# A change to a kernel

A Trainium2 kernel in raw Bass. Each change is traced through the code before it is run; then its result is given, and at the end why.

## The inputs

From the reference program:

~~~python
kernel_name = 'mk_adaln_d1_jaxref_r4_a0b2dc'
_drawn_inputs = setup_inputs
def setup_inputs(seed: int=0):
    np.random.seed(seed)
    _w = jnp.asarray
    def _L0_attn_setup():
        import jax, jax.numpy as jnp
        import numpy as np
        N_Q_HEAD = 32
        N_KV_HEAD = 8
        N_EMBD = 1024
        B, T = (2, 512)
        key = jax.random.key(seed)
        ks = jax.random.split(key, 5)
        s = 0.02
        return {'x': jax.random.normal(ks[0], (B, T, N_EMBD), dtype=jnp.float32), 'Wq': jax.random.normal(ks[1], (N_EMBD, N_EMBD), dtype=jnp.float32) * s, 'Wk': jax.random.normal(ks[2], (N_EMBD // (N_Q_HEAD // N_KV_HEAD), N_EMBD), dtype=jnp.float32) * s, 'Wv': jax.random.normal(ks[3], (N_EMBD // (N_Q_HEAD // N_KV_HEAD), N_EMBD), dtype=jnp.float32) * s, 'Wo': jax.random.normal(ks[4], (N_EMBD, N_EMBD), dtype=jnp.float32) * s, 'bo': jnp.zeros((N_EMBD,), dtype=jnp.float32)}
    _L0_attn_in = _L0_attn_setup()
    def _L0_ffn_setup():
        import jax, jax.numpy as jnp
        import numpy as np
        HIDDEN = 1024
        INTER = 2752
        def _ternary_quantize(w):
            scale = jnp.mean(jnp.abs(w))
            return jnp.clip(jnp.round(w / scale), -1.0, 1.0) * scale
        key = jax.random.key(seed)
        kx, kg, ku, kd = jax.random.split(key, 4)
        x = jax.random.normal(kx, (2, 512, HIDDEN), dtype=jnp.float32)
        w_gate = _ternary_quantize(jax.random.normal(kg, (INTER, HIDDEN), dtype=jnp.float32) * 0.02)
        w_up = _ternary_quantize(jax.random.normal(ku, (INTER, HIDDEN), dtype=jnp.float32) * 0.02)
        w_down = _ternary_quantize(jax.random.normal(kd, (HIDDEN, INTER), dtype=jnp.float32) * 0.02)
        return {'x': x, 'w_gate': w_gate, 'w_up': w_up, 'w_down': w_down}
    _L0_ffn_in = _L0_ffn_setup()
    _L0_c = _w((lambda *s: np.random.randn(*s).astype(np.float32) * 0.05)(1, 1024))
    _L0_wmod = _w((lambda *s: np.random.randn(*s).astype(np.float32) * 0.05)(1024, 6 * 1024) * 1024 ** (-0.5))
    _d = {'L0_attn_x': _L0_attn_in['x'], 'L0_attn_Wq': _L0_attn_in['Wq'], 'L0_attn_Wk': _L0_attn_in['Wk'], 'L0_attn_Wv': _L0_attn_in['Wv'], 'L0_attn_Wo': _L0_attn_in['Wo'], 'L0_attn_bo': _L0_attn_in['bo'], 'L0_ffn_w_gate': _L0_ffn_in['w_gate'], 'L0_ffn_w_up': _L0_ffn_in['w_up'], 'L0_ffn_w_down': _L0_ffn_in['w_down'], 'L0_c': _L0_c, 'L0_wmod': _L0_wmod}
    _x0 = _d['L0_attn_x']
    _d['L0_attn_x'] = jax.random.normal(jax.random.fold_in(jax.random.key(seed), 1), (1, 2048, 1024), dtype=_x0.dtype)
    del _x0
    return _d
def setup_inputs(seed=0):
    import zlib
    import numpy as np
    out = dict(_drawn_inputs(seed))
    spreads = {'L0_attn_bo': (0.0, 1.983)}
    factors = {'L0_attn_Wq': 8.0, 'L0_attn_Wk': 8.0, 'L0_attn_Wv': 8.0, 'L0_attn_Wo': 8.0}
    for name, (base, spread) in spreads.items():
        noise = np.random.default_rng([zlib.crc32(name.encode()), seed]).standard_normal(out[name].shape)
        drawn = base * np.exp(spread * noise) if base else spread * noise
        out[name] = jnp.asarray(drawn.astype(out[name].dtype))
    for name, factor in factors.items():
        out[name] = (out[name] * factor).astype(out[name].dtype)
    return out
~~~

## The kernel

This version passes the check below. Parts that the changes do not touch are left out, as marked.

~~~python
import concourse.bass as bass
from concourse import mybir
from contextlib import ExitStack
F32 = mybir.dt.float32
F32R = mybir.dt.float32r
I8 = mybir.dt.int8
ALU = mybir.AluOpType
ACT = mybir.ActivationFunctionType
AX = mybir.AxisListType
P = 128
T = 2048
D = 1024
FT = D // P
TT = T // P
NB = 512
QB = T // NB
HQ, HKV, DH = 32, 8, 32
GH = HQ // HKV
INTER = 2752
IT = -(-INTER // P)
LASTI = INTER - (IT - 1) * P
# ... lines 22 to 25 left out
HALF_W = FT * P
QW = D // 4
SHARED = max(6 * HALF_W, IT * QW)
# ... lines 29 to 38 left out
class Links:
    def __init__(self, eng, sem, per_round=0):
        self.eng, self.sem, self.per_round = eng, sem, per_round
# ... lines 42 to 45 left out
    def link(self, ins):
        self.n += 1
        ins.then_inc(self.sem, 1)
        self.eng.wait_ge(self.sem, self.base + self.n)
# ... lines 50 to 58 left out
def stage_modulation_and_qkv(nc, ctx, c, wmod, x, wq_t, wk_t, wv_t, mod_dram, q_dram, k_dram, v_dram, modT, ident):
# ... lines 60 to 63 left out
    BT = NB // P
# ... lines 65 to 68 left out
    with ExitStack() as st:
# ... lines 70 to 73 left out
        def sem(name):
            return st.enter_context(nc.semaphore("qkv_" + name))
# ... lines 76 to 90 left out
        rows = sb("mod_rows", [P, NB])
# ... lines 92 to 118 left out
        def _(sp):
# ... lines 120 to 128 left out
            for k in range(FT):
                load_wmod(k)
                if k in (0, 1, 5):
                    load_x((0, 1, 5).index(k))
            for t in range(3, TT):
                load_x(t)
                if t % BT == BT - 1 and t // BT >= 2:
                    g = t // BT - 1
                    sp.wait_ge(mod_rows, g + 1)
                    for j in ((0, 1), (2, 3))[g - 1]:
                        sp.dma_start(mod_dram[g * GW + j * NB:g * GW + (j + 1) * NB].rearrange("(a n) -> a n", a=1),
                                     rows[32 * j:32 * j + 1, :]).then_inc(row_stored, 16)
            sp.wait_ge(row_stored, 16 * 4)
        @block.gpsimd
        def _(pool):
# ... lines 144 to 153 left out
            for b in range(QB):
                for m in range(MT):
# ... lines 156 to 163 left out
                    if i is not None:
                        if i == 0:
                            pool.wait_ge(w_split, MW)
                        elif i == 1:
# ... lines 168 to 174 left out
        def _(act):
            def weights_hi(m):
                act.wait_ge(w_loaded[m % 2], 16 * (m // 2 + 1))
                nc.scalar.copy(w[0][:, m], wraw[m % 2]).then_inc(w_hi, 1)
# ... lines 179 to 189 left out
            def v_out(t):
# ... lines 191 to 193 left out
                nc.scalar.copy(vo[t % 2][:], vp[t % 2][:, 0:VW]).then_inc(v_evac, 1)
# ... lines 195 to 223 left out
        def _(v):
# ... lines 225 to 238 left out
            def split_tile(t):
                b, cols = t // BT, slice(t % BT * P, (t % BT + 1) * P)
# ... lines 241 to 243 left out
                nc.vector.tensor_copy(hT[b % 2][0][:, :, cols], aff[:]).then_inc(h_hi, 1)
                v.wait_ge(h_hi, t + 1)
                nc.vector.tensor_tensor(hT[b % 2][1][:, :, cols], aff[:], hT[b % 2][0][:, :, cols].bitcast(F32),
# ... lines 247 to 255 left out
            def mod_rows_out(g):
# ... lines 257 to 259 left out
                nc.vector.tensor_copy(rows[:], modp[:]).then_inc(mod_rows, 1)
            def mod_columns(g):
                v.wait_ge(mod_T, g + 1)
                cols = modT[:, g * 16:(g + 1) * 16].rearrange("p (j c) -> p c j", c=4)
                ins = nc.vector.tensor_copy(cols, modp[:].rearrange("p (c j r) -> p c j r", c=4, r=32)[:, :, :, 0])
# ... lines 265 to 274 left out
            for t in range(FT):
                last = nc.vector.tensor_scalar(crep[:, t, :], ones[:], cwork[:, 0, t:t + 1], None, ALU.mult)
            last.then_inc(crep_done, 1)
# ... lines 278 to 307 left out
        def _(pe):
            def modulation(g, k, buf, loaded):
                pe.wait_ge(*loaded)
                for j in range(4):
                    last = nc.tensor.matmul(modp[32 * j:32 * j + 32, :], crep[:, k, :], buf[:, j * NB:(j + 1) * NB],
                                            start=(k == 0), stop=(k == FT - 1))
                last.then_inc(mod_used, 1)
            def modulation_T(g):
                pe.wait_ge(mod_rows, g + 1)
                for k in range(NB // P):
                    ins = nc.tensor.transpose(modp[:, k * P:(k + 1) * P], rows[:, k * P:(k + 1) * P], ident[:])
# ... lines 319 to 339 left out
                    if b == 0:
                        pe.wait_ge(w_split, m + 1)
                    if cc >= QKB:
                        pe.wait_ge(qk_evac, cc - QKB + 1)
                    for k in range(FT):
                        for n, (a, z) in enumerate(TERMS):
                            ins = nc.tensor.matmul(qkp[cc % QKB][:], w[a][:, m, k, :], hT[b % 2][z][:, k, :],
                                                   start=(k == 0 and n == 0), stop=(k == FT - 1 and n == 2))
                    ins.then_inc(qk_acc, 1)
                    if b + 1 < QB and m < 2 * BT and m % 2 == 1:
                        transposes((b + 1) * BT + m // 2)
                    i = mod_place(b, m)
                    if i is not None:
                        if m == 0:
                            pe.wait_ge(mod_done, b)
                        modulation(b, m, wmod_12[i % 2], (wmod_loaded[i % 2], 16 * (i // 2 + 1)))
                    if mod_place(b, FT - 1) is not None and m == FT:
                        modulation_T(b)
                if b == 0:
                    pe.wait_ge(w_split, MW)
                for t in range(BT):
                    tt = b * BT + t
                    if tt >= 2:
                        pe.wait_ge(v_evac, tt - 1)
                    for k in range(FT):
                        for n, (a, z) in enumerate(TERMS):
                            ins = nc.tensor.matmul(vp[tt % 2][:, 0:VW].rearrange("p (m c) -> p m c", c=P),
                                                   hT[b % 2][z][:, k, t * P:(t + 1) * P], w[a][:, MT:MW, k, :],
                                                   start=(k == 0 and n == 0), stop=(k == FT - 1 and n == 2))
                    ins.then_inc(v_acc, 1)
def stage_attention(nc, ctx, q_dram, k_dram, v_dram, y_dram, ident, wo_t, wo_raw, wo_loaded):
    NU = HKV * QB
    SR = 3 * DH
    KT = T // P
    NTURN = GH * (NB // P) * (T // NB)
    NT1 = NTURN + 1
    NSM = 4
    TQ = 4
    NP, NS = 8, 4
# ... lines 379 to 385 stand in the diff
        def sb(name, shape, dt=F32):
            return st.enter_context(nc.sbuf_tensor("att_" + name, shape, dt))
        def pb(name, width=NB):
            return st.enter_context(nc.psum_tensor("att_" + name, [P, width], F32))
        def sem(name):
            return st.enter_context(nc.semaphore("att_" + name))
        ks = [sb(f"k_stack{i}", [SR + 2, T], F32R) for i in range(2)]
        qs = [sb(f"q_stack{i}", [SR + 2, GH, NB], F32R) for i in range(4)]
        vg = [sb(f"v_head{i}", [P, KT, DH]) for i in range(2)]
        pr = [sb(f"exp{i}", [P, GH * NB]) for i in range(NP)]
        ps = [sb(f"exp_pair{i}", [P, GH * NB]) for i in range(NS)]
        last_quad = sb("exp_last_quad", [P, GH * NB])
        ones = sb("ones", [P, DH])
        cmax = [sb(f"chunk_max{i}", [P, NTURN]) for i in range(2)]
        rmax = [sb(f"row_max{i}", [P, GH * NB // P]) for i in range(2)]
        mT = [sb(f"max_T_{n}", [GH * NB // P, P], F32R) for n in ("hi", "lo")]
        ysb = [sb(f"y_raw{i}", [P, NB]) for i in range(2)]
        den = [sb(f"den{i}", [P, NB]) for i in range(2)]
        rden = [sb(f"rden{i}", [P, NB]) for i in range(2)]
        yo = [sb(f"y_out{i}", [P, NB]) for i in range(2)]
        stp = [pb(f"scores_T{i}") for i in range(2)]
        smp = [pb(f"scores{i}") for i in range(NSM)]
        yp, dp = pb("y_acc"), pb("den_acc")
        q_loaded, k_loaded, v_loaded = [sem(f"q_loaded{i}") for i in range(4)], sem("k_loaded"), sem("v_loaded")
        st_ready, exp_done = sem("scoresT_ready"), sem("exp_done")
        sm_ready, sm_done = sem("scores_ready"), sem("scores_consumed")
        mT_hi, mT_done, m_stored = sem("max_T_hi"), sem("max_T_done"), sem("max_rows_stored")
        pv_done, pair_done, den_done = sem("pv_done"), sem("pair_done"), sem("den_done")
        quad_done, last_quad_done = sem("quad_done"), sem("last_quad_done")
        y_copied, den_copied, y_done, y_stored = sem("y_copied"), sem("den_copied"), sem("y_done"), sem("y_stored")
        const_done = sem("consts_done")
        rmax_done, rden_done = sem("row_max_done"), sem("rden_done")
        block = st.enter_context(nc.Block())
        BODY = 2 * QB
        LOOPS = (NU - 1) // BODY
        def turns(k):
            if k + LEAD < KT:
                return 1, range(PER * (k + LEAD), PER * (k + LEAD + 1))
            return 2, range(PER * (k + LEAD - KT), PER * (k + LEAD - KT + 1))
        def units(eng, unit):
            unit(0, 0, 0)
            with eng.Fori(0, LOOPS) as it:
# ... lines 428 to 431 left out
        def is_first(u):
            return isinstance(u, int) and u == 0
        def nth_turn(u, q):
            return q if is_first(u) else u * NT1 + (q if q >= TQ else q - 1)
        def nth_transpose(u):
            return u * NT1 + (NTURN if beyond(u, 1) else NT1 + TQ - 1)
        def turn_buffer(u, c, q):
            return smp[nth_turn(u if is_first(u) else BODY + c, q) % NSM]
        def transpose_buffer(u, c):
            return smp[nth_transpose(u if beyond(u, 1) else c) % NSM][0:GH * NB // P, 0:P]
        def beyond(u, n):
            return isinstance(u, int) and u + n >= NU
        @block.sync
        def _(sp):
# ... lines 446 to 474 left out
            def unit(u, c, g):
                if not beyond(u, 3):
                    if not is_first(u):
# ... lines 478 to 485 left out
                if not is_first(u):
# ... lines 487 to 491 left out
        def _(pool):
            def unit(u, c, g):
                for j in range(PAIRS):
# ... lines 495 to 497 left out
                    elif j == 2 and not is_first(u):
# ... lines 499 to 501 left out
                    if j % 2 == 1 and j < PAIRS - 1:
                        pool.wait_ge(pair_done, NP // 2 + j + 1 + u * PAIRS)
                        first = ps[(j - 1) % NS]
                        nc.gpsimd.tensor_tensor(first[:], first[:], ps[j % NS][:], ALU.add).then_inc(quad_done, 1)
# ... lines 506 to 508 left out
        def _(act):
            def copy_y(u, c):
                act.wait_ge(pv_done, NP + KT + u * KT)
                act.wait_ge(y_done, u + 1)
                nc.scalar.copy(ysb[c % 2][:], yp[:]).then_inc(y_copied, 1)
            def copy_den(u, c):
                act.wait_ge(den_done, 2 + QUADS + u * QUADS)
                nc.scalar.copy(den[c % 2][:], dp[:]).then_inc(den_copied, 1)
            def unit(u, c, g):
                for k in range(KT):
# ... lines 519 to 525 left out
                    if k == 0 and not is_first(u):
                        copy_y(u - 1, c - 1)
                    if k == 7 and not is_first(u):
# ... lines 529 to 534 left out
        def _(v):
# ... lines 536 to 549 left out
            def recip(u, c, n):
                cols = slice(n * NB // RP, (n + 1) * NB // RP)
                v.wait_ge(den_copied, u + 1)
                nc.vector.reciprocal(rden[c % 2][:, cols], den[c % 2][:, cols]).then_inc(rden_done, 1)
            def last_quad_part(u, n):
                cols = slice(n * NB, (n + 1) * NB)
                v.wait_ge(pair_done, NP // 2 + PAIRS + u * PAIRS)
                v.wait_ge(den_done, 2 + u * QUADS)
                ins = nc.vector.tensor_tensor(last_quad[:, cols], ps[(PAIRS - 2) % NS][:, cols],
                                              ps[(PAIRS - 1) % NS][:, cols], ALU.add)
# ... lines 560 to 566 left out
            def unit(u, c, g):
                for k in range(KT):
                    n, ahead = turns(k)
                    for i, q in enumerate(ahead):
# ... lines 571 to 574 left out
                        if i == 0 and not is_first(u):
# ... lines 576 to 579 left out
                        if i == 2 and k == KT - 1 and not is_first(u):
# ... lines 581 to 583 left out
                if not is_first(u):
# ... lines 585 to 605 left out
        def _(pe):
# ... lines 607 to 625 left out
            def by_v(u, c, g, k):
                pe.wait_ge(exp_done, 2 + GH * (k + 1) + u * (GH * KT))
                if k == 0:
                    pe.wait_ge(y_copied, u)
                    if c % QB == 0:
                        pe.wait_ge(v_loaded, 16 + g * 16)
                for h in range(GH):
                    ins = nc.tensor.matmul(yp[h * DH:(h + 1) * DH, :], vg[c // QB % 2][:, k, :],
                                           pr[k % NP][:, h * NB:(h + 1) * NB], start=(k == 0), stop=(k == KT - 1))
                ins.then_inc(pv_done, 1)
            def denominators(u, i):
                if i < QUADS - 1:
                    pe.wait_ge(quad_done, i + 1 + u * (QUADS - 1))
                    quad = ps[2 * i % NS]
                else:
                    pe.wait_ge(last_quad_done, u + 1)
                    quad = last_quad
                if i == 0:
                    pe.wait_ge(den_copied, u)
                for h in range(GH):
                    ins = nc.tensor.matmul(dp[h * DH:(h + 1) * DH, :], ones[:], quad[:, h * NB:(h + 1) * NB],
                                           start=(i == 0), stop=(i == QUADS - 1))
                ins.then_inc(den_done, 1)
            def unit(u, c, g):
                for k in range(KT):
                    n, ahead = turns(k)
                    ahead = [] if beyond(u, n) else list(ahead)
                    def ahead_turn():
                        for q in ahead[:1]:
                            turn(u + n, (c + n) % BODY, g + (c % QB + n) // QB, q)
                        del ahead[:1]
                    if k == 0:
                        pe.wait_ge(m_stored, 32 + u * 32)
                    scores_t(u, c, k, 0)
                    if k == TSTEP and not beyond(u, 1):
                        transpose_max(u + 1, (c + 1) % BODY)
                    ahead_turn()
                    scores_t(u, c, k, 1)
                    if k > 0:
# ... lines 665 to 679 stand in the diff
            for q in range(NTURN):
                turn(0, 0, 0, q)
            for q in range(PER * LEAD):
                if q == TQ:
                    transpose_max(0, 0)
                turn(1, 1, 0, q)
            units(pe, unit)
            by_v(NU - 1, (NU - 1) % BODY, HKV - 1, KT - 1)
            for i in (QUADS - 2, QUADS - 1):
                denominators(NU - 1, i)
def stage_out_projection(nc, ctx, x, y_dram, bo, mod_dram, x1_dram, wo_raw, h2_hi, h2lo_dram, modT, ident,
                         wo_loaded, wg_t, wu_t, shared, h2_lo0, gu_loaded, lo0_loaded):
    with ExitStack() as st:
        def sb(name, shape, dt=F32):
            return st.enter_context(nc.sbuf_tensor("wo_" + name, shape, dt))
        def pb(name, width=2 * NB):
            return st.enter_context(nc.psum_tensor("wo_" + name, [P, width], F32))
        def sem(name):
            return st.enter_context(nc.semaphore("wo_" + name))
        w = [sb(f"wo_{n}", [P, FT, D], F32R) for n in ("hi", "lo")]
        yraw, y2, y4 = ([shared[n][:, i * HALF_W:(i + 1) * HALF_W].rearrange("p (k t) -> p k t", t=P) for i in (j, j + 1)]
                        for n, j in ((0, 0), (1, 2), (1, 4)))
        ysp = [y2, y4]
        xt = [sb(f"x1_tile{i}", [P, D]) for i in range(2)]
        xn = sb("x1_norm", [P, D])
        work = sb("gated", [P, D])
        gate, bias = sb("gate_a", [P, D]), sb("bo_rows", [P, D])
        stats, mv, s = sb("ln2_stats", [P, 12]), sb("ln2_mv", [P, 2]), sb("ln2_s", [P, 8])
        aff = sb("h2_affine", [P, FT, P])
        lo = [sb(f"h2_lo{i}", [P, FT, P], F32R) for i in range(2)]
        acc = [pb(f"wo_acc{i}") for i in range(2)]
        tr = pb("h2_T")
        w_hi, w_split = sem("wo_hi"), sem("wo_split")
        g_loaded, y_loaded, x_loaded = (
            sem("gate_loaded"), [sem(f"y_loaded{i}") for i in range(2)], [sem(f"x_loaded{i}") for i in range(2)])
        y_hi, y_split, acc_done, x1_done, x1_stored = (
            sem("y_hi"), sem("y_split"), sem("acc_done"), sem("x1_done"), sem("x1_stored"))
        var_done, root_done, xn_done, tr_done, aff_done = (
            sem("var_done"), sem("root_done"), sem("xn_done"), sem("tr_done"), sem("aff_done"))
# ... lines 719 to 726 left out
        BT = NB // P
        def tiles(eng, tile):
            for t in range(2):
                tile(t, t, 0, t)
            with eng.Fori(0, (MID - 2) // 2) as i:
# ... lines 732 to 775 left out
        def _(act):
            def hi_of_y(t, j, h):
                act.wait_ge(y_loaded[j], h * 16 + 16)
                nc.scalar.copy(ysp[j][0], yraw[j]).then_inc(y_hi, 1)
            act.wait_ge(wo_loaded, 16 * FT)
            for k in range(FT):
                nc.scalar.copy(w[0][:, k, :], wo_raw[:, k, :]).then_inc(w_hi, 1)
# ... lines 783 to 799 left out
        def _(v):
# ... lines 801 to 815 left out
            def split(t, j):
                v.wait_ge(aff_done, t + 1)
                v.wait_ge(lo_stored, t * 16)
                for half in range(2):
                    fs = slice(half * FT // 2, (half + 1) * FT // 2)
# ... lines 821 to 848 left out
        def _(pe):
            def project(t, j):
                pe.wait_ge(y_split, t + 1)
                for half in range(2):
                    for k in range(FT):
                        if half == 0 and isinstance(t, int) and t == 0:
# ... lines 855 to 866 left out
                pe.wait_ge(aff_done, t)
                for f in range(FT):
                    ins = nc.tensor.transpose(tr[:, f * P:(f + 1) * P], xn[:, f * P:(f + 1) * P], ident[:])
                ins.then_inc(tr_done, 1)
            project(0, 0)
            tiles(pe, tile)
def gate_of(nc, ln, gate, work):
    ln.link(nc.vector.tensor_scalar(work[:], gate[:], -1.0, 0.25, ALU.mult, ALU.max))
    ln.link(nc.vector.tensor_tensor(work[:], work[:], gate[:], ALU.max))
    ln.link(nc.vector.tensor_scalar(gate[:], gate[:], 0.0, 2.0, ALU.is_ge, ALU.mult))
    ln.link(nc.vector.tensor_scalar_add(gate[:], gate[:], -1.0))
    ln.link(nc.vector.tensor_tensor(gate[:], gate[:], work[:], ALU.mult))
def trunc_tail(nc, v, ln, out, rnd, mag, sgn, tmp):
    ln.link(nc.vector.tensor_tensor(tmp, rnd, mag, ALU.is_gt))
    ln.link(nc.vector.tensor_tensor(rnd, rnd, tmp, ALU.subtract))
    return nc.vector.tensor_tensor(out, rnd, sgn, ALU.mult)
def load_gate_up(sp, raw, wg_t, wu_t, first, loaded):
    for n, wt in enumerate((wg_t, wu_t)):
        sp.dma_start(raw[:, n * HALF_W:(n + 1) * HALF_W].rearrange("p (k c) -> p k c", c=P),
                     wt.rearrange("(k p) n -> p k n", p=P)[:, :, bass.ds(first, P)]).then_inc(loaded, 16)
def stage_gate_up(nc, ctx, wg_t, wu_t, h2_hi, h2_lo0, h2lo_dram, inter_dram, shared,
                  gu_loaded, lo0_loaded, wd_t, down_loaded):
    with ExitStack() as st:
        def sb(name, shape, dt=F32):
            return st.enter_context(nc.sbuf_tensor("gu_" + name, shape, dt))
        def pb(name):
            return st.enter_context(nc.psum_tensor("gu_" + name, [P, NB], F32))
        def sem(name):
            return st.enter_context(nc.semaphore("gu_" + name))
        h2_lo = [h2_lo0] + [sb(f"h2_lo{b}", [P, FT, NB], F32R) for b in range(1, QB)]
        wraw = [shared[0], sb("w_raw1", [P, 2 * HALF_W])]
        w = [[shared[1][:, n * 2 * HALF_W:(n + 1) * 2 * HALF_W] for n in (1, 2)],
             [sb(f"w_{n}1", [P, 2 * HALF_W], F32R) for n in ("hi", "lo")]]
        sig = sb("sigmoid", [P, NB])
        val, mag, sgn, rnd = sb("value", [P, NB]), sb("magnitude", [P, NB]), sb("sign", [P, NB]), sb("rounded", [P, NB])
        out = [sb(f"inter{i}", [P, NB], I8) for i in range(2)]
        gp, up = [pb(f"gate_acc{i}") for i in range(2)], [pb(f"up_acc{i}") for i in range(2)]
        h_loaded = [lo0_loaded] + [sem(f"h2lo_loaded{b}") for b in range(1, QB)]
        w_loaded, w_hi, w_split = [gu_loaded, sem("w_loaded1")], sem("w_hi"), sem("w_split")
# ... lines 906 to 912 stand in the diff
        def tiles(eng, tile):
            with eng.Fori(0, (IT - 2) // 2) as it:
                for j in range(2):
# ... lines 916 to 921 stand in the diff
                first = INTER - P if isinstance(i, int) and i == IT - 1 else i * P
                load_gate_up(sp, wraw[j], wg_t, wu_t, first, w_loaded[j])
            for b in range(1, QB):
                for t in range(TT // QB):
                    sp.dma_start(h2_lo[b][:, :, t * P:(t + 1) * P].bitcast(F32),
                                 h2lo_dram[b * (TT // QB) + t].bitcast(F32)).then_inc(h_loaded[b], 16)
                if b == 1:
                    load_w(1, 1)
            with sp.Fori(0, (IT - 4) // 2) as it:
                for j in range(2):
                    sp.wait_ge(w_split, it * 2 + (j + 1))
                    load_w(it * 2 + (j + 2), j)
            for i in range(IT - 2, IT):
                sp.wait_ge(w_split, i - 1)
# ... lines 936 to 951 stand in the diff
                act.wait_ge(w_loaded[j], h * 32 + 32)
                for n in range(2):
                    cols = slice(n * HALF_W, (n + 1) * HALF_W)
                    nc.scalar.copy(w[j][0][:, cols], wraw[j][:, cols]).then_inc(w_hi, 1)
            def tile(i, j, h, last):
                for n in range(QB):
                    act.wait_ge(g_acc, n + 1 + i * QB)
                    act.wait_ge(val_done, n + 2 + i * QB)
                    nc.scalar.activation(sig[:], gp[n % 2][:], ACT.Sigmoid, scale=1.0 / 128.0).then_inc(sig_done, 1)
                    act.wait_ge(val_done, n + 3 + i * QB)
                    nc.scalar.activation(mag[:], val[:], ACT.Abs)
                    nc.scalar.activation(sgn[:], val[:], ACT.Sign).then_inc(parts_done, 1)
                    if n == 1 and not last:
                        act.wait_ge(u_acc, 1 + i * QB)
                        weights_hi(1 - j, h + j)
            weights_hi(0, 0)
            tiles(act, tile)
        @block.vector
        def _(v):
            ln = Links(v, dve)
            def weights_lo(i, j):
                for n in range(2):
                    cols = slice(n * HALF_W, (n + 1) * HALF_W)
                    v.wait_ge(w_hi, i * 2 + (n + 1))
                    ins = nc.vector.tensor_tensor(w[j][1][:, cols], wraw[j][:, cols], w[j][0][:, cols].bitcast(F32),
                                                  ALU.subtract)
                    ins.then_inc(gate_split if n == 0 else w_split, 1)
            def tile(i, j, h, last):
                for n in range(QB):
                    ln.base, ln.n = i * (QB * LINKS) + n * LINKS, 0
                    v.wait_ge(sig_done, n + 1 + i * QB)
                    v.wait_ge(out_done, n + 1 + i * QB)
                    ln.link(nc.vector.scalar_tensor_tensor(out=rnd[:], in0=gp[n % 2][:], scalar=1.0 / 128.0,
                                                           in1=sig[:], op0=ALU.mult, op1=ALU.mult))
                    v.wait_ge(u_acc, n + 2 + i * QB)
                    ln.link(nc.vector.tensor_tensor(rnd[:], up[n % 2][:], rnd[:], ALU.mult))
# ... lines 988 to 994 stand in the diff
                        weights_lo(i + 1, 1 - j)
            v.sem_inc(val_done, 2)
            v.sem_inc(out_done, 1)
            v.sem_inc(u_acc, 1)
            weights_lo(0, 0)
            tiles(v, tile)
        @block.tensor
        def _(pe):
            def tile(i, j, h, last):
                pe.wait_ge(gate_split, i + 1)
                for n in range(QB):
                    pe.wait_ge(val_done, n + 1 + i * QB)
                    pe.wait_ge(h_loaded[n], 16 * TT // QB)
                    for m, (bank, done) in enumerate(((gp, g_acc), (up, u_acc))):
                        if m == 1 and n == 0:
                            pe.wait_ge(w_split, i + 1)
                        for k in range(FT):
                            h2 = h2_hi[k * 2 // FT][:, k % (FT // 2), n * NB:(n + 1) * NB], h2_lo[n][:, k, :]
                            for q, (a, z) in enumerate(TERMS):
                                ins = nc.tensor.matmul(bank[n % 2][:], w[j][a][:, m * HALF_W + k * P:m * HALF_W + (k + 1) * P],
                                                       h2[z],
                                                       start=(k == 0 and q == 0), stop=(k == FT - 1 and q == 2))
                        ins.then_inc(done, 1)
            tiles(pe, tile)
def load_down(sp, raw, wd_t, q, loaded):
    raw = raw[:, 0:IT * QW].rearrange("p (k n) -> p k n", n=QW)
    cols = slice(q * QW, (q + 1) * QW)
    sp.dma_start(raw[:, 0:IT - 1, :], wd_t[0:(IT - 1) * P, cols].rearrange("(k p) n -> p k n", p=P)).then_inc(loaded, 16)
    sp.dma_start(raw[0:LASTI, IT - 1, :], wd_t[(IT - 1) * P:INTER, cols]).then_inc(loaded, 16)
def stage_down(nc, ctx, wd_t, mod_dram, x1_dram, inter_dram, out, shared_raw, lhs_room, down_loaded):
    NQ = D // QW
    with ExitStack() as st:
        def sb(name, shape, dt=F32):
            return st.enter_context(nc.sbuf_tensor("dn_" + name, shape, dt))
        def sem(name):
            return st.enter_context(nc.semaphore("dn_" + name))
        inter = sb("inter_all", [P, IT, T], I8)
        wraw = shared_raw[:, 0:IT * QW].rearrange("p (k n) -> p k n", n=QW)
        w = [[sb(f"wd_{n}{i}", [P, IT, QW], F32R) for n in ("hi", "lo")] for i in range(2)]
        room = lhs_room[:].rearrange("p k t -> p (k t)")
        lhs = [room[:, i * IT * P:(i + 1) * IT * P].rearrange("p (k t) -> p k t", t=P) for i in range(2)]
        gate = sb("gate_b", [P, D])
        gwork = sb("gate_work", [P, D])
        x1t = [sb(f"x1_part{i}", [P, QW]) for i in range(2)]
        ot = [sb(f"out_part{i}", [P, QW]) for i in range(2)]
        raw, val, mag, sgn, rnd = (sb(n, [P, QW]) for n in ("down", "value", "magnitude", "sign", "rounded"))
        acc = [st.enter_context(nc.psum_tensor(f"down_acc{i}", [P, NB], F32)) for i in range(2)]
        i_loaded, w_loaded, w_hi, w_split, g_loaded = (
            [sem(f"inter_loaded{b}") for b in range(QB)], down_loaded, sem("wd_hi"), sem("wd_split"), sem("gateb_loaded"))
# ... lines 1044 to 1053 stand in the diff
            for q in range(NQ):
                if before:
                    before(q)
                first = 2 if q == 0 else 0
                for t in range(first):
                    step(t, t, t, 0, q)
                with eng.Fori(0, (TT - 2 - first) // 2) as i:
                    for j in range(2):
                        step(i * 2 + (q * TT + j + first), i * 2 + (j + first), j, i + (q * TT + first) // 2, q)
                for t in range(TT - 2, TT):
                    step(q * TT + t, t, t % 2, (q * TT + t) // 2, q)
        @block.sync
# ... lines 1066 to 1072 stand in the diff
                    sp.wait_ge(w_split, len(PARTS) + q)
                    load_down(sp, shared_raw, wd_t, q + 1, w_loaded)
            def load_x1(t, j, q):
                sp.dma_start(x1t[j][:], x1_dram[bass.ds(t * P, P), q * QW:(q + 1) * QW]).then_inc(x_loaded[j], 16)
            load_x1(0, 0, 0)
            load_x1(1, 1, 0)
            def step(s, t, j, h, q):
                sp.wait_ge(o_done, s + 2)
                sp.dma_start(out[0, bass.ds(t * P, P), q * QW:(q + 1) * QW], ot[j][:]).then_inc(o_stored, 16)
                if not isinstance(t, int) or t + 2 < TT:
                    load_x1(t + 2, j, q)
                elif q + 1 < NQ:
                    load_x1(t + 2 - TT, j, q + 1)
            steps(sp, step, before)
            sp.wait_ge(o_stored, 16 + 16 * NQ * TT)
        @block.gpsimd
        def _(pool):
            pool.dma_start(gate[:], mod_dram[5 * D:6 * D].rearrange("(a d) -> a d", a=1).broadcast_to([P, D])
                           ).then_inc(g_loaded, 16)
            for q in range(1, NQ):
                pool.wait_ge(w_loaded, 32 * (q + 1))
                if q >= 2:
                    pool.wait_ge(acc_done, 2 + TT * (q - 1))
                for rows, ks in ((slice(0, P), full), (slice(0, LASTI), slice(IT - 1, IT))):
                    ins = nc.gpsimd.tensor_copy(w[q % 2][0][rows, ks], wraw[rows, ks])
                ins.then_inc(w_hi, 1)
                pool.wait_ge(w_hi, len(PARTS) + q)
                for rows, ks in ((slice(0, P), full), (slice(0, LASTI), slice(IT - 1, IT))):
                    ins = nc.gpsimd.tensor_tensor(w[q % 2][1][rows, ks], wraw[rows, ks],
                                                  w[q % 2][0][rows, ks].bitcast(F32), ALU.subtract)
                ins.then_inc(w_split, 1)
        @block.scalar
        def _(act):
            def tile_of_inter(s, t, j):
                act.wait_ge(acc_done, s + 1)
# ... lines 1108 to 1113 stand in the diff
                    tile_of_inter(s + 1, 0, 1 - j)
                act.wait_ge(acc_done, s + 3)
                act.wait_ge(val_done, s + 1)
                nc.scalar.mul(raw[:], acc[j][:, 0:QW], 128.0).then_inc(raw_done, 1)
                act.wait_ge(val_done, s + 2)
                nc.scalar.activation(mag[:], val[:], ACT.Abs)
                nc.scalar.activation(sgn[:], val[:], ACT.Sign).then_inc(parts_done, 1)
            act.wait_ge(w_loaded, 32)
# ... lines 1122 to 1131 stand in the diff
            ln = Links(v, dve)
            v.sem_inc(acc_done, 2)
            v.sem_inc(raw_done, 2)
            v.sem_inc(val_done, 1)
            v.sem_inc(o_done, 1)
            v.sem_inc(o_stored, 16)
            for n, (rows, ks) in enumerate(PARTS):
                v.wait_ge(w_hi, n + 1)
                nc.vector.tensor_tensor(w[0][1][rows, ks], wraw[rows, ks], w[0][0][rows, ks].bitcast(F32),
                                        ALU.subtract).then_inc(w_split, 1)
            v.wait_ge(g_loaded, 16)
            gate_of(nc, ln, gate, gwork)
            setup = ln.n
            def step(s, t, j, h, q):
                ln.base, ln.n = s * LINKS + setup, 0
                v.wait_ge(raw_done, s + 3)
                nc.vector.tensor_scalar(val[:], raw[:], 127.0, -128.0, ALU.min, ALU.max).then_inc(val_done, 1)
                v.wait_ge(parts_done, s + 1)
                v.wait_ge(o_done, s + 1)
                ln.link(nc.vector.tensor_scalar(rnd[:], mag[:], RNE, -RNE, ALU.add, ALU.add))
                ln.link(trunc_tail(nc, v, ln, rnd[:], rnd[:], mag[:], sgn[:], val[:]))
                ln.link(nc.vector.tensor_tensor(rnd[:], rnd[:], gate[:, q * QW:(q + 1) * QW], ALU.mult))
                v.wait_ge(x_loaded[j], h * 16 + 16)
                v.wait_ge(o_stored, s * 16 + 16)
                nc.vector.tensor_tensor(ot[j][:], x1t[j][:], rnd[:], ALU.add).then_inc(o_done, 1)
            steps(v, step)
# ... lines 1158 to 1166 stand in the diff
                    rows = slice(0, LASTI if k == IT - 1 else P)
                    for n in range(2):
                        ins = nc.tensor.matmul(acc[j][:, 0:QW], lhs[j][rows, k, :], w[q % 2][n][rows, k, :],
                                               start=(k == 0 and n == 0), stop=(k == IT - 1 and n == 1))
                ins.then_inc(acc_done, 1)
            steps(pe, step, before=lambda q: q and pe.wait_ge(w_split, len(PARTS) + q))
def build(nc, x, wq_t, wk_t, wv_t, wo_t, bo, wg_t, wu_t, wd_t, c, wmod, out):
    mod_dram = nc.dram_tensor("mod_scratch", [6 * D], F32).ap()
    q_dram = nc.dram_tensor("q_scratch", [2, HQ * DH, T], F32).ap()
    k_dram = nc.dram_tensor("k_scratch", [2, HKV * DH, T], F32).ap()
    v_dram = nc.dram_tensor("v_scratch", [T, HKV * DH], F32).ap()
    y_dram = nc.dram_tensor("y_scratch", [HQ * DH, T], F32).ap()
    x1_dram = nc.dram_tensor("x1_scratch", [T, D], F32).ap()
    h2lo_dram = nc.dram_tensor("h2lo_scratch", [TT, P, FT, P], F32).ap()
    inter_dram = nc.dram_tensor("inter_scratch", [IT, P, T], I8).ap()
    with ExitStack() as ctx:
        modT = ctx.enter_context(nc.sbuf_tensor("mod_cols", [P, 48], F32))
        ident = ctx.enter_context(nc.sbuf_tensor("ident", [P, P], F32))
        stage_modulation_and_qkv(nc, ctx, c, wmod, x, wq_t, wk_t, wv_t, mod_dram, q_dram, k_dram, v_dram, modT, ident)
        wo_raw, h2_hi0 = overlay(nc, ctx, ("wo_raw", [P, FT, D], F32), ("h2_hi0", [P, FT // 2, T], F32R))
        wo_loaded = ctx.enter_context(nc.semaphore("wo_preloads"))
        stage_attention(nc, ctx, q_dram, k_dram, v_dram, y_dram, ident, wo_t, wo_raw, wo_loaded)
        shared = overlay(nc, ctx, ("shared_raw", [P, SHARED], F32), ("shared_split", [P, SHARED], F32R))
        gu_loaded = ctx.enter_context(nc.semaphore("gate_up_w_preloads"))
        lo0_loaded = ctx.enter_context(nc.semaphore("h2lo_preloads"))
        down_loaded = ctx.enter_context(nc.semaphore("down_preloads"))
        with nc.sbuf_tensor("h2_hi1", [P, FT // 2, T], F32R) as h2_hi1, nc.sbuf_tensor("h2_lo0", [P, FT, NB], F32R) as h2_lo0:
            h2_hi = [h2_hi0, h2_hi1]
            stage_out_projection(nc, ctx, x, y_dram, bo, mod_dram, x1_dram, wo_raw, h2_hi, h2lo_dram, modT, ident,
                                 wo_loaded, wg_t, wu_t, shared, h2_lo0, gu_loaded, lo0_loaded)
            stage_gate_up(nc, ctx, wg_t, wu_t, h2_hi, h2_lo0, h2lo_dram, inter_dram, shared,
                          gu_loaded, lo0_loaded, wd_t, down_loaded)
        stage_down(nc, ctx, wd_t, mod_dram, x1_dram, inter_dram, out, shared[0], h2_hi0, down_loaded)
def kernel(**inputs):
    import numpy as np
    import concourse.bacc as bacc
    from concourse.bass_utils import run_bass_kernel_spmd
    def by_tiles(w):
        w = np.asarray(w)
# ... lines 1206 to 1226 left out
~~~

## The check

Each version is built for the chip and then run in the instruction-level simulator with its race detector on. The run must end, and the outputs must be finite and agree with the reference within bounds. A version can fail by a data race, a semaphore race, a deadlock, NaN or inf, wrong values, a read of memory that it has not written, or a refusal by the build. The simulator fills memory that was never written with NaN and refuses most reads of bytes that still belong to an earlier tile.

## Change 1, to the kernel above

~~~diff
--- before.py
+++ after.py
@@ -379,7 +379,7 @@
     PAIRS, QUADS = KT // 2, KT // 4
     RP = 8
     TSTEP = 14
-    DEN_AHEAD, DEN_LATE = (10, 13), (1, 8)
+    DEN_AHEAD, DEN_LATE = (9, 12), (0, 7)
     PER = NTURN // KT
     LEAD = KT - TSTEP + 1
     with ExitStack() as st:
@@ -665,15 +665,15 @@
                         by_v(u, c, g, k - 1)
                     elif not is_first(u):
                         by_v(u - 1, (c - 1) % BODY, g, KT - 1)
-                    if k in DEN_AHEAD:
-                        denominators(u, DEN_AHEAD.index(k))
-                    if k in DEN_LATE and not is_first(u):
-                        denominators(u - 1, 2 + DEN_LATE.index(k))
                     scores_t(u, c, k, 2)
                     ahead_turn()
                     scores_t(u, c, k, 3)
                     ahead_turn()
                     ahead_turn()
+                    if k in DEN_AHEAD:
+                        denominators(u, DEN_AHEAD.index(k))
+                    if k in DEN_LATE and not is_first(u):
+                        denominators(u - 1, 2 + DEN_LATE.index(k))
             pe.sem_inc(pv_done, NP)
             pe.sem_inc(den_done, 2)
             pe.wait_ge(const_done, 1)
@@ -906,7 +906,7 @@
         g_acc, u_acc, sig_done, val_done, parts_done, out_done, out_stored = (
             sem("gate_acc_done"), sem("up_acc_done"), sem("sigmoid_done"), sem("value_done"), sem("abs_sign_done"),
             sem("inter_done"), sem("inter_stored"))
-        gate_split = sem("gate_w_split")
+        gate_split, last_stored = sem("gate_w_split"), sem("last_inter_stored")
         dve = sem("gu_dve_links")
         LINKS = 5
         block = st.enter_context(nc.Block())
@@ -916,6 +916,12 @@
                     tile(it * 2 + j, j, it, False)
             for i in range(IT - 2, IT):
                 tile(i, i % 2, i // 2, i == IT - 1)
+        def store_inter(eng, i, last):
+            rows = slice(P - LASTI, P) if last else slice(0, P)
+            for n in range(QB):
+                eng.wait_ge(out_done, n + 2 + i * QB)
+                eng.dma_start(inter_dram[i, 0:LASTI if last else P, n * NB:(n + 1) * NB], out[n % 2][rows, :]
+                              ).then_inc(last_stored if last else out_stored, 16)
         @block.sync
         def _(sp):
             def load_w(i, j):
@@ -936,16 +942,15 @@
                 load_w(i, i % 2)
             sp.wait_ge(u_acc, 1 + QB * (IT - 1))
             load_down(sp, shared[0], wd_t, 0, down_loaded)
+            store_inter(sp, IT - 1, True)
+            sp.wait_ge(last_stored, 16 * QB)
         @block.gpsimd
         def _(pool):
             def tile(i, j, h, last):
-                rows = slice(P - LASTI, P) if last else slice(0, P)
-                for n in range(QB):
-                    pool.wait_ge(out_done, n + 2 + i * QB)
-                    pool.dma_start(inter_dram[i, 0:LASTI if last else P, n * NB:(n + 1) * NB], out[n % 2][rows, :]
-                                   ).then_inc(out_stored, 16)
+                if not last:
+                    store_inter(pool, i, False)
             tiles(pool, tile)
-            pool.wait_ge(out_stored, 16 * QB * IT)
+            pool.wait_ge(out_stored, 16 * QB * (IT - 1))
         @block.scalar
         def _(act):
             def weights_hi(j, h):
@@ -988,7 +993,9 @@
                     nc.vector.tensor_scalar(val[:], rnd[:], 127.0, -128.0, ALU.min, ALU.max).then_inc(val_done, 1)
                     v.wait_ge(parts_done, n + 1 + i * QB)
                     ln.link(nc.vector.tensor_scalar(rnd[:], mag[:], RNE, -RNE, ALU.add, ALU.add))
-                    if n:
+                    if n and last:
+                        v.wait_ge(last_stored, n * 16)
+                    elif n:
                         v.wait_ge(out_stored, n * 16 + i * (QB * 16))
                     trunc_tail(nc, v, ln, out[n % 2][:], rnd[:], mag[:], sgn[:], val[:]).then_inc(out_done, 1)
                     if n == 1 and not last:
@@ -1044,10 +1051,12 @@
         lhs_done, acc_done, raw_done, val_done, parts_done, o_done, o_stored, x_loaded = (
             sem("inter_tile_done"), sem("down_acc_done"), sem("down_copied"), sem("down_clipped"), sem("down_abs_sign"),
             sem("out_done"), sem("out_stored"), [sem(f"x1_loaded{i}") for i in range(2)])
+        early_loaded, early_done = sem("early_inter_loaded"), sem("early_inter_tiles_done")
         dve = sem("down_dve_links")
         LINKS = 5
         full = slice(0, IT - 1)
         PARTS = [(slice(0, P), slice(k, min(k + 4, IT - 1))) for k in range(0, IT - 1, 4)]
+        EARLY, LATE = slice(0, IT // 2), slice(IT // 2, IT - 1)
         PARTS.append((slice(0, LASTI), slice(IT - 1, IT)))
         block = st.enter_context(nc.Block())
         def steps(eng, step, before=None):
@@ -1066,7 +1075,10 @@
         def _(sp):
             for b in range(QB):
                 cols = slice(b * NB, (b + 1) * NB)
-                sp.dma_start(inter[:, full, cols], inter_dram[full, :, cols].rearrange("k p t -> p k t")).then_inc(i_loaded[b], 16)
+                if b == 0:
+                    sp.dma_start(inter[:, EARLY, cols], inter_dram[EARLY, :, cols].rearrange("k p t -> p k t")).then_inc(early_loaded, 16)
+                rest = LATE if b == 0 else full
+                sp.dma_start(inter[:, rest, cols], inter_dram[rest, :, cols].rearrange("k p t -> p k t")).then_inc(i_loaded[b], 16)
                 sp.dma_start(inter[0:LASTI, IT - 1, cols], inter_dram[IT - 1, 0:LASTI, cols]).then_inc(i_loaded[b], 16)
             def before(q):
                 if q + 1 < NQ:
@@ -1108,6 +1120,9 @@
                 nc.scalar.copy(lhs[j][:, full, :], inter[:, full, bass.ds(t * P, P)])
                 nc.scalar.copy(lhs[j][0:LASTI, IT - 1, :], inter[0:LASTI, IT - 1, bass.ds(t * P, P)]).then_inc(lhs_done, 1)
             def step(s, t, j, h, q):
+                if isinstance(s, int) and s == 1:
+                    for b in range(1, QB):
+                        act.wait_ge(i_loaded[b], 32)
                 if not isinstance(t, int) or t + 1 < TT:
                     tile_of_inter(s + 1, t + 1, 1 - j)
                 elif q + 1 < NQ:
@@ -1122,10 +1137,12 @@
             for n, (rows, ks) in enumerate(PARTS):
                 nc.scalar.copy(w[0][0][rows, ks], wraw[rows, ks]).then_inc(w_hi, 1)
                 if n == 2:
+                    act.wait_ge(early_loaded, 16)
+                    nc.scalar.copy(lhs[0][:, EARLY, :], inter[:, EARLY, 0:P]).then_inc(early_done, 1)
+                if n == 3:
                     act.wait_ge(i_loaded[0], 32)
-                    tile_of_inter(0, 0, 0)
-            for b in range(1, QB):
-                act.wait_ge(i_loaded[b], 32)
+                    nc.scalar.copy(lhs[0][:, LATE, :], inter[:, LATE, 0:P])
+                    nc.scalar.copy(lhs[0][0:LASTI, IT - 1, :], inter[0:LASTI, IT - 1, 0:P]).then_inc(lhs_done, 1)
             steps(act, step)
         @block.vector
         def _(v):
@@ -1158,9 +1175,15 @@
         @block.tensor
         def _(pe):
             def step(s, t, j, h, q):
-                pe.wait_ge(lhs_done, s + 1)
+                first = isinstance(s, int) and s == 0
+                if first:
+                    pe.wait_ge(early_done, 1)
+                else:
+                    pe.wait_ge(lhs_done, s + 1)
                 pe.wait_ge(raw_done, s + 1)
                 for k in range(IT):
+                    if first and k == EARLY.stop:
+                        pe.wait_ge(lhs_done, 1)
                     if isinstance(s, int) and s == 0:
                         part = k // 4 if k < IT - 1 else len(PARTS) - 1
                         pe.wait_ge(w_split, part + 1)
~~~

### Trace

1. The hunks in order.
 - a. `DEN_AHEAD, DEN_LATE` go from (10,13),(1,8) to (9,12),(0,7).
 - b. In the attention PE unit, the `denominators` calls move from between `scores_t` 1 and 2 to the end of step k. This touches bank `dp`, tiles `ps`, `last_quad`, `ones`, and semaphores `den_done`, `quad_done`, `last_quad_done`, `den_copied`.
 - c. New semaphore `last_stored` in the gate/up stage.
 - d. `store_inter` helper, with `out[n % 2]` as source and `inter_dram` as destination.
 - e. Sync stores the last tile and waits 16*QB; gpsimd stores only the other tiles and waits 16*QB*(IT-1).
 - f. Vector: the wait before writing `out` in the last tile becomes `last_stored`.
 - g. Down stage: `early_loaded`, `early_done`, and slices `EARLY`, `LATE`.
 - h. Sync splits the first `inter` load.
 - i. Scalar: waits for blocks 1 to 3 move into step 1, and the first `lhs` tile is copied in parts.
 - j. PE: step 0 waits on `early_done`, then on `lhs_done` at `EARLY.stop`.

2. Denominator order. KT = 16, PAIRS = 8, QUADS = 4. The old order over units was (u-1,2) at 1, (u-1,3) at 8, (u,0) at 10, (u,1) at 13. The new one is 0, 7, 9, 12, the same sequence, so each `den_done` count still names the same group. The start flag on i == 0 and stop on i == 3 keep `dp` accumulation intact. The tail after `units` still issues i = 2, 3 for the last unit.

3. Can the earlier placement deadlock? Quad 0 at the end of k = 9 needs exps 0 to 3, and quad 1 at k = 12 needs exps 4 to 7. Quad 2 of u-1 at k = 0 needs exps 8 to 11 of u-1. The scores for all of these are already issued on PE. The last quad at k = 7 needs `last_quad_done`, and `last_quad_part` waits on `pair_done` for exps 12 to 15 of u-1 and on `den_done` >= 2 + (u-1)*4, both earlier. The `k` at which vector issues those parts lies in lines left out. The printed waits form no cycle. `den(u,0)` waits `den_copied` >= u, fed by `copy_den(u-1)`, for which (u-1,3) at k = 7 is issued before. The operands have unchanged waits.

4. Store counts in the gate/up stage. INTER = 2752 gives IT = 22, so the last tile is i = 21, and QB = 4. Number the stores g = 4i + n; buffer `out[n % 2]` is used by g of the same parity. Gpsimd issues g = 0 to 83, and its total 16*4*21 = 1344 matches its final wait. Sync issues g = 84 to 87 on `last_stored`, total 64, matching `sp.wait_ge(last_stored, 16 * QB)`.

5. Does Sync block the stage? `sp.wait_ge(u_acc, 1 + QB * (IT - 1))` needs 85, which is the initial 1 plus the 84 groups of tiles 0 to 20. It does not need a tile-21 store. After that `load_down` is issued without a completion wait, then store 84 waits `out_done` >= 86. Vector gives `out_done` its initial 1 and one per part, so part 84 brings 86. Part 84 needs no store wait because n = 0. No cycle exists.

6. Is each reuse of `out` ordered? First trip, i = 0: n = 1 waits `out_stored` >= 16, n = 2 waits 32, n = 3 waits 48. A write of part g must follow the read by store g-2. For i = 5, n = 3 the wait is 48 + 320 = 368, which is 23 stores, g = 0 to 22, and that covers g-2 = 21. For i = 6, n = 0 there is no wait, but part 24 needs store 22, which the previous wait covered. For i = 6, n = 1, part 25 needs store 23; the wait 16 + 384 = 400 is 25 stores, 0 to 24, and covers it.

7. Last tile. The final `out_stored` wait that vector makes is at i = 20, n = 3: 48 + 1280 = 1328, which is 83 stores, g = 0 to 82. Part 84 (n = 0, `out[0]`) needs store 82: covered. Part 85 (n = 1, `out[1]`) needs store 83, the gpsimd DMA of tile 20, n = 3, which reads `out[1]`. The code now runs `if n and last: v.wait_ge(last_stored, n * 16)`, so it waits 16, meaning Sync's store 84 alone. Before the change the wait would have been 16 + 1344 = 1360, which included store 83.

8. Could another path order store 83 before that write? `store_inter(sp, ...)` waits only on `out_done`, a vector increment, never on `out_stored`. The sole other `out_stored` wait is gpsimd's last line, and gpsimd then signals nobody within the block. The Trainium skill's DMA page says DMAs are not ordered across engines, and that only the completion semaphore's full count shows that a DMA is finished, so completion of store 84 does not imply completion of store 83. PE and Scalar wait on no store semaphore in their printed lines. The read of `out[1]` by store 83 and the `trunc_tail` write of `out[1]` in part 85 are therefore unordered. Parts 86 and 87 need stores 84 and 85: waits 32 and 48 cover those.

9. Increments on `last_stored`: store 85 is issued only after part 85 is written, which follows the wait for 16. No later DMA can fill the count early. `out_stored` increments remain counted in full. No semaphore race appears here.

10. Down stage loads. `EARLY` is 0 to 10, `LATE` is 11 to 20, and row tile 21 is loaded apart. `i_loaded[0]` receives LATE and the last rows, 32 in all; `early_loaded` receives 16. All 22 row tiles are covered. The DRAM rows were completed by the waits on both queues before the stage ended.

11. Scalar and PE. PARTS has seven entries, so n == 2 and n == 3 both occur. The EARLY copy follows `early_loaded` >= 16, and the LATE and last copies follow `i_loaded[0]` >= 32, then increment `lhs_done` to 1. PE reads k = 0 to 10 after `early_done` and waits `lhs_done` >= 1 at k = 11. Two copies before one increment sit on Scalar, a strict FIFO engine by the skill's PSUM page, with the increment on the later one. Step 0 copies tile 1, columns 128 to 255, within block 0. The waits for blocks 1 to 3 come at s = 1, an integer because q = 0 unrolls two steps, well before tile 4 reads column 512. The dropped `acc_done` >= 1 guarded no earlier reader of `lhs[0]` in this stage.

12. Weighing. The attention move keeps counts and sequence, with one placement unseen. The down-stage split closes. The gate/up handoff leaves one WAR pair on `out[1]` with no semaphore edge on any schedule: store 83 on the gpsimd queue against part 85 on vector. The values would probably still be right, since a tile of matmuls separates them, but a happens-before detector should report it. The forecast is a data race.

Verdict before the run: it fails with a data race (chance of passing: 5 in 100).

### Result

The version failed with a data race.

~~~text
RaceCondition: Single-core race (core 0)
WRITE(gu_inter1) without proper synchronization with prior op READ(gu_inter1) that updates gu_inter_stored to 1344, but this WRITE only waited on gu_inter_stored >= 1328. The prior op is SDMA packets on SWDGE queue 0 (qPoolDynamic) engines 0,1,2,3,4,5,6,7,8,9,10,11,12,13,14,15 (#209 on engine 0).
Prior Instruction I-21408 :  PL DMACopy wait:S[gu_inter_done]>=85 out=[dt.int8@inter_scratch_set+5244416:[[2048, 128], [1, 512]]] in=[dt.int8@gu_inter1_set:[[512, 128], [1, 512]]] queue=qPoolDynamic mode=Copy oob_is_err=True cce_op=AluOpType.bypass single_packet=False ant_dge_precooked=False  update:S[gu_inter_stored]+=16
Current Instruction I-21975 : DVE TensorTensor wait:S[gu_gu_dve_links]>=430 out=[dt.int8@gu_inter1_set:[[512, 128], [1, 512]]] in=[dt.float32@gu_rounded_set:[[512, 128], [1, 512]], dt.float32@gu_sign_set:[[512, 128], [1, 512]]] op=AluOpType.mult  update:S[gu_inter_done]++1
~~~

## Trying a fix

Step 7 found this fault. The prior read is store 83 on `qPoolDynamic`, issued at `gu_inter_done` >= 85 and raising `gu_inter_stored` to 1344; the write is part 85, covered only to 1328. Part 85 must itself wait for 1344, beside its wait on `last_stored`.

~~~diff
--- before.py
+++ after.py
@@ -995,4 +995,6 @@
                     ln.link(nc.vector.tensor_scalar(rnd[:], mag[:], RNE, -RNE, ALU.add, ALU.add))
                     if n and last:
+                        if n == 1:
+                            v.wait_ge(out_stored, i * (QB * 16))
                         v.wait_ge(last_stored, n * 16)
                     elif n:
~~~

At i = 21 the new wait is 21 * 64 = 1344, the full total of `out_stored`, so it is reachable and leaves no uncounted increment. Store 83 needs only part 83, hence no cycle. Parts 86 and 87 keep their waits on `last_stored`. A second fault could still show in the down-stage split, or in the moved denominators, part of whose waits are left out; the printed counts there agree. Chance of passing: 91 in 100.

The patched version passed the check.

The patched version passed, which confirms the cause; it was not run on a chip. The wait for 1344 counts all 84 Pool stores and cures the fault. It restores order that part 85 had before the change and gives up no part of the change. Slot `out[0]` needs no such wait, since 1328 covers store 82. The down-stage split and the denominator move ran along but were not tested alone.

## Why change 1 failed

The deciding rule, in the Trainium skill's DMA page, is that a DMA's own full semaphore count shows it done; the completion of a DMA on another queue does not.

Part 85 waited for no count that includes store 83, so a chip may send tile 21 bytes as tile 20 rows; this was not run on a chip.

The trace in hindsight. The forecast was right, by the real cause. Steps 7 and 8 decided it.

Step 12 is false in "a tile of matmuls separates them". Group 85 on PE waits `val_done` >= 86, met by the clip of part 83, which comes before store 83 is issued. The waits therefore place group 85 after that clip, not after the store, and group 84 may start earlier still. That the values would stay right is a guess, not run.

Step 3 rested on left-out lines for where the vector adds the last quad. The patched version keeps that move and the down-stage split, and passes, so neither shows a deadlock or a race in the simulator.

To carry over. When the last stores of a double buffer move to another queue with their own semaphore, check that the first reuse of each slot is still ordered, by a wait of its own or by an earlier one, after the old queue's last store from that slot; here slot 0 was covered and slot 1 was one store short.
